# A change to a kernel

A Trainium2 kernel in raw Bass. Each change is traced through the code before it is run; then its result is given, and at the end why.

## The inputs

From the reference program:

~~~python
kernel_name = 'mk_adaln_ffn_d1_seqx_r4_f74301'
_drawn_inputs = setup_inputs
def setup_inputs(seed: int=0):
    np.random.seed(seed)
    _w = jnp.asarray
    def _rec_inputs():
        import jax
        import jax.numpy as jnp
        _rk = jax.random.key(seed)
        x = -1.394e-06 + 0.9999 * jax.random.normal(jax.random.fold_in(_rk, 1), (16, 256, 512), jnp.float32)
        _lenS = 256 - jax.random.randint(jax.random.fold_in(_rk, 7), (16,), 0, max(1, 256 // 4) + 1, jnp.int32)
        _lenS2 = 256 - jax.random.randint(jax.random.fold_in(_rk, 8), (16,), 0, max(1, 256 // 4) + 1, jnp.int32)
        cond_2048 = -0.00499425 + 1.0058 * jax.random.normal(jax.random.fold_in(_rk, 11), (16, 512), jnp.float32)
        return (x, cond_2048)
    x, cond_2048 = _rec_inputs()
    def _L0_cond_setup():
        import jax, jax.numpy as jnp
        import numpy as np
        B, T, D = (16, 128, 512)
        key = jax.random.key(seed)
        k0, k1, k2, k3 = jax.random.split(key, 4)
        scale = 1.0 / np.sqrt(D)
        return {'initial_state': jax.random.normal(k0, (B, D), jnp.float32), 'inputs': jax.random.normal(k1, (B, T, D), jnp.float32), 'W_ih': jax.random.normal(k2, (D, 3 * D), jnp.float32) * scale, 'W_hh': jax.random.normal(k3, (D, 3 * D), jnp.float32) * scale, 'b_ih': jnp.zeros((3 * D,), jnp.float32), 'b_hh': jnp.zeros((3 * D,), jnp.float32)}
    _L0_cond_all = _L0_cond_setup()
    _L0_cond_in = {k: v for k, v in _L0_cond_all.items() if k in ('W_ih', 'W_hh', 'b_ih', 'b_hh')}
    del _L0_cond_all
    def _L0_ffn_setup():
        import jax, jax.numpy as jnp
        import numpy as np
        IN_F, OUT_F = (512, 512)
        N_EXPERTS, RANK, TOP_K = (8, 128, 2)
        key = jax.random.key(seed)
        k_x, k_r, k_a, k_b = jax.random.split(key, 4)
        hidden_states = jax.random.normal(k_x, (4, 1024, IN_F), dtype=jnp.float32)
        router_w = jax.random.normal(k_r, (IN_F, N_EXPERTS), dtype=jnp.float32) * IN_F ** (-0.5)
        Wa = jax.random.normal(k_a, (N_EXPERTS, IN_F, RANK), dtype=jnp.float32) * IN_F ** (-0.5)
        Wb = jax.random.normal(k_b, (N_EXPERTS, RANK, OUT_F), dtype=jnp.float32) * RANK ** (-0.5)
        return {'hidden_states': hidden_states, 'router_w': router_w, 'Wa': Wa, 'Wb': Wb}
    _L0_ffn_all = _L0_ffn_setup()
    _L0_ffn_in = {k: v for k, v in _L0_ffn_all.items() if k in ('router_w', 'Wa', 'Wb')}
    del _L0_ffn_all
    return {'x': x, 'cond_2048': cond_2048, 'L0_cond_W_ih': _L0_cond_in['W_ih'], 'L0_cond_W_hh': _L0_cond_in['W_hh'], 'L0_cond_b_ih': _L0_cond_in['b_ih'], 'L0_cond_b_hh': _L0_cond_in['b_hh'], 'L0_ffn_router_w': _L0_ffn_in['router_w'], 'L0_ffn_Wa': _L0_ffn_in['Wa'], 'L0_ffn_Wb': _L0_ffn_in['Wb']}
def setup_inputs(seed=0):
    import zlib
    import numpy as np
    out = dict(_drawn_inputs(seed))
    spreads = {'L0_cond_b_ih': (0.0, 0.1), 'L0_cond_b_hh': (0.0, 0.1)}
    factors = {}
    for name, (base, spread) in spreads.items():
        noise = np.random.default_rng([zlib.crc32(name.encode()), seed]).standard_normal(out[name].shape)
        drawn = base * np.exp(spread * noise) if base else spread * noise
        out[name] = jnp.asarray(drawn.astype(out[name].dtype))
    for name, factor in factors.items():
        out[name] = (out[name] * factor).astype(out[name].dtype)
    return out
~~~

## The kernel

This version passes the check below. Parts that the changes do not touch are left out, as marked.

~~~python
from contextlib import ExitStack
import concourse.bass as bass
from concourse import mybir
F32 = mybir.dt.float32
F16 = mybir.dt.float16
U32 = mybir.dt.uint32
ALU = mybir.AluOpType
ACT = mybir.ActivationFunctionType
P = 128
PART_SCALE = 128.0
PROD_SCALE = PART_SCALE * PART_SCALE
TERMS = ((0, 0), (0, 1), (1, 0))
NORM_FLOOR = 1e-12
HN, RG, ZG = 0, 1, 2
def wait(eng, sem, value):
    if value > 0:
        eng.wait_ge(sem, value)
def gru_moe_kernel(nc, x, cond, W_ih, W_hh, b_ih, b_hh, router_w, Wa, Wb, out):
    B, T, D = x.shape
    NE, _, R = Wa.shape
    K = D // P
    S = P // B
    NB = T // S
    assert B * 2 == 32 and R == P and D == K * P and K == 4 and NE == S == 8
    x_blocks = x.rearrange("b (n t) d -> n t b d", t=S)
    out_blocks = out.rearrange("b (n t) d -> n t b d", t=S)
    with ExitStack() as ctx:
        def sb(name, shape, dt=F32):
            return ctx.enter_context(nc.sbuf_tensor(name, shape, dt))
        def ps(name, shape):
            return ctx.enter_context(nc.psum_tensor(name, shape, F32))
        def sem(name):
            return ctx.enter_context(nc.semaphore(name))
        HH_STAGES = 2
        whh32 = sb("whh32", [P, HH_STAGES, 3, K, P])
        wih32 = sb("wih32", [P, K, 3, D])
        ih_place = wih32[:, :, :, :].rearrange("p k g n -> p (k g n)")
        hh_place = whh32[:, :, :, :, :].rearrange("p k g j c -> p (k g j c)")
        wb32 = ih_place[:, 0:NE * D].rearrange("p (e n) -> p e n", e=NE)
        wa32 = [place[:, n0:n0 + 2 * NE * R].rearrange("p (k e r) -> p k e r", k=2, e=NE)[:, k, :, :]
                for place, n0 in ((ih_place, NE * D), (hh_place, 0)) for k in range(2)]
# ... lines 42 to 45 left out
        wa = sb("wa", [P, 2, K, NE, R], F16)
        wb = sb("wb", [P, 2, NE, D], F16)
# ... lines 48 to 64 left out
        XIN, XS = 5, 3
        cond_sb = sb("cond_sb", [P, P])
# ... lines 67 to 72 left out
        HB = 3
# ... lines 74 to 102 left out
        acc = sb("acc", [P, D])
        outb = sb("outb", [P, D])
        gates = [ps(f"gates{i}", [P, 4 * P]) for i in range(2)]
        pairs = [ps(f"pairs{i}", [P, 4 * P]) for i in range(2)]
        nbank = ps("nbank", [P, 4 * P])
        ybank = ps("ybank", [P, 4 * P])
        obank = ps("obank", [P, 4 * P])
        rbank = ps("rbank", [P, 4 * P])
        consts_ready = sem("consts_ready")
        cond_loaded = sem("cond_loaded")
        bias_loaded = sem("bias_loaded")
        bias_step = sem("bias_step")
        whh_loaded = [sem(f"whh{k}_loaded") for k in range(K)]
        wih_loaded = [sem(f"wih{k}_loaded") for k in range(K)]
        wa_loaded, wb_loaded, rw_loaded = sem("wa_loaded"), sem("wb_loaded"), sem("rw_loaded")
        hi_split = sem("hi_split")
        weights_split = sem("weights_split")
# ... lines 120 to 127 left out
        seeded = sem("seeded")
        gi_done = sem("gi_done")
        gi_ready = sem("gi_ready")
# ... lines 131 to 133 left out
        z_turned = sem("z_turned")
# ... lines 135 to 143 left out
        both_parts_ready = sem("both_parts_ready")
# ... lines 145 to 157 left out
        ylo_ready = sem("ylo_ready")
        o_done = sem("o_done")
        acc_done = sem("acc_done")
        out_sent = sem("out_sent")
        N_CONST = 18
        SQ_STEPS, TOP_STEPS, RN_STEPS, COMB_STEPS = 2, 2, 2, 4
        DOWN, UP, ADD = S + 4, S + 5, S + 5
        AHEAD = 4
        SPLITS = []
        def split_ih(k):
            for g in range(2):
                src = wih32[:, k, g, :].rearrange("p (j c) -> p j c", j=K)
                parts = [wx[:, p, k, :, g * P:(g + 1) * P] for p in range(2)]
                SPLITS.append((wih_loaded[k], 16, src, parts[0], [(src, parts[0], parts[1])]))
            rows = wih32[:, k, 2, :].rearrange("p (j m c) -> p j m c", m=K, c=32)
            cols = [win[:, p, k, :, :].rearrange("p m (j c) -> p j m c", c=32) for p in range(2)]
            low = [(rows[:, :, m, :], cols[0][:, :, m, :], cols[1][:, :, m, :]) for m in range(K)]
            SPLITS.append((wih_loaded[k], 16, rows, cols[0], low))
        def split_hh(k):
            for g, col in ((0, RG), (1, ZG), (2, HN)):
                src = whh32[:, k % HH_STAGES, g, :, :]
                parts = [whh[:, p, k, :, col * P:(col + 1) * P] for p in range(2)]
                SPLITS.append((whh_loaded[k], 16, src, parts[0], [(src, parts[0], parts[1])]))
        for k in (0, 2, 1, 3):
            split_ih(k)
        N_IH_SPLITS = len(SPLITS)
        split_hh(0)
        split_hh(1)
        GI_AT = len(SPLITS)
        split_hh(2)
        split_hh(3)
        N_GRU_SPLITS = len(SPLITS)
        SPLITS.append((rw_loaded, 16 * K, rw32[:, :, :], rw[:, 0, :, :],
                       [(rw32[:, :, :], rw[:, 0, :, :], rw[:, 1, :, :])]))
        for e in range(0, NE, 2):
            SPLITS.append((wb_loaded, 16, wb32[:, e:e + 2, :], wb[:, 0, e:e + 2, :],
                           [(wb32[:, e:e + 2, :], wb[:, 0, e:e + 2, :], wb[:, 1, e:e + 2, :])]))
        for k in range(K):
            SPLITS.append((wa_loaded, 16 * K * K, wa32[k], wa[:, 0, k, :, :],
                           [(wa32[k], wa[:, 0, k, :, :], wa[:, 1, k, :, :])]))
        def splits_before(n):
            return sum(len(SPLITS[i][4]) for i in range(n))
        LATE_SPLITS = [[N_GRU_SPLITS + n for n in ns] for ns in ([], [0], [1], [2], [3], [4, 5], [6], [7, 8])]
        X_AT = 6
        def past(n):
            return n // S % HB
        block = ctx.enter_context(nc.Block())
        @block.sync
        def _(sp):
            def load_x(b):
                wait(sp, acc_done, (b - XIN) * NE + 1)
                sp.dma_start(xin[:, b % XIN, :], x_blocks[b]).then_inc(xin_loaded[b % 2], 16)
            def turn_x(b):
                sp.wait_ge(xlo_ready, b + 1)
                wait(sp, pair_done, S // 2 * (b - XS + 1))
                wait(sp, gi_done, K * (b - XS + 1))
                for part in range(2):
                    sp.dma_start_transpose(xs[:, b % XS, part, :, :], xh[:, b % 2, part, :]).then_inc(x_turned[b % 2], 16)
            def store(f):
                sp.wait_ge(acc_done, (f + 1) * NE)
                sp.dma_start(out_blocks[f], outb[:, :]).then_inc(out_sent, 16)
            def load_ih(k):
                sp.dma_start(wih32[:, k, :, :].rearrange("p g n -> p (g n)"), W_ih[k * P:(k + 1) * P, :]
                             ).then_inc(wih_loaded[k], 16)
            def load_hh(k):
                if k >= HH_STAGES:
                    sp.wait_ge(weights_split, splits_before(N_IH_SPLITS + 3 * (k - HH_STAGES + 1)))
                sp.dma_start(whh32[:, k % HH_STAGES, :, :, :].rearrange("p g j c -> p (g j c)"),
                             W_hh.rearrange("(j k c) n -> k j c n", j=K, k=K)[k]).then_inc(whh_loaded[k], 16)
            load_x(0)
            load_x(1)
            load_ih(0)
            load_ih(1)
            sp.wait_ge(consts_ready, 2)
            for j in range(K):
                for tile, vector in ((bias_h, b_hh), (bias_i, b_ih)):
                    sp.dma_start(tile[32 * j:32 * j + 2, :, :],
                                 vector.rearrange("(o g j c) -> j o g c", o=1, g=3, j=K)[j].broadcast_to([2, 3, P])
                                 ).then_inc(bias_loaded, 16)
                n0 = 2 * D + j * P
                sp.dma_start(bias_n[32 * j:32 * j + K, :], b_ih[n0:n0 + P].rearrange("(m c) -> m c", c=32)
                             ).then_inc(bias_loaded, 16)
                sp.dma_start(cond_sb[32 * j:32 * j + B, :], cond[:, j * P:(j + 1) * P]).then_inc(cond_loaded, 16)
            turn_x(0)
            turn_x(1)
            load_x(2)
            load_hh(1)
            load_x(3)
            for k in range(K):
                sp.dma_start(rw32[:, k, :], router_w.rearrange("(j k c) e -> k j c e", j=K, k=K)[k]
                             ).then_inc(rw_loaded, 16)
            load_hh(2)
            load_hh(3)
            turn_x(2)
            sp.wait_ge(weights_split, splits_before(N_GRU_SPLITS))
            sp.dma_start(wb32, Wb.rearrange("e r n -> r e n")).then_inc(wb_loaded, 16)
            for k in range(K):
                for j in range(K):
                    d0 = j * P + k * 32
                    sp.dma_start(wa32[k][32 * j:32 * j + 32, :, :],
                                 Wa[:, d0:d0 + 32, :].rearrange("e p r -> p e r")).then_inc(wa_loaded, 16)
            for i in range(NB + 2):
                if i >= 2:
# ... lines 261 to 263 left out
                if i + 3 < NB:
                    turn_x(i + 3)
            sp.wait_ge(out_sent, 16 * NB)
        @block.gpsimd
        def _(pool):
            nc.gpsimd.memset(cond_sb[:, :], 0.0).then_inc(consts_ready, 1)
            nc.gpsimd.memset(bias_h[:, :, :], 0.0)
            nc.gpsimd.memset(bias_i[:, :, :], 0.0)
# ... lines 272 to 280 left out
            nc.gpsimd.memset(step_rows[:, 1:2], 1.0).then_inc(consts_ready, 1)
            pool.wait_ge(consts_ready, 10)
            for j in range(K):
                own = slice(32 * j, 32 * j + B)
                nc.gpsimd.memset(low_row[32 * j:32 * j + 1, :], 0.0)
                nc.gpsimd.memset(step_rows[own, 0:1], 1.0).then_inc(consts_ready, 1)
                nc.gpsimd.memset(step_rows[own, 1:2], 0.0).then_inc(consts_ready, 1)
            def split_x(b):
                pool.wait_ge(xhi_ready, b + 1)
                pool.wait_ge(x_scaled, b - 2)
                pool.wait_ge(both_parts_ready, 2 * ((b - 3) * S + X_AT + 3))
                nc.gpsimd.tensor_tensor(xh[:, b % 2, 1, :], x128[:, :], xh[:, b % 2, 0, :], ALU.subtract
                                        ).then_inc(xlo_ready, 1)
            def add_squares(f):
                pool.wait_ge(sq_ready, f + 1)
                nc.gpsimd.tensor_tensor(sq2[:, :], sq[:, 0:2 * P], sq[:, 2 * P:4 * P], ALU.add).then_inc(sq_step, 1)
                pool.wait_ge(sq_step, f * SQ_STEPS + 1)
                wait(pool, ssum_done, f)
                nc.gpsimd.tensor_tensor(sqs[:, :], sq2[:, 0:P], sq2[:, P:2 * P], ALU.add).then_inc(sq_step, 1)
            def invert_norm(f):
                r0, most = f * RN_STEPS, NORM_FLOOR * PROD_SCALE
                pool.wait_ge(ssum_read, f + 1)
                nc.gpsimd.tensor_scalar(normf[:, :], ssum[:, :], PROD_SCALE, most * most, ALU.mult, ALU.max
                                        ).then_inc(rnorm_step, 1)
                pool.wait_ge(rnorm_step, r0 + 1)
                wait(pool, wt_ready, f)
                nc.gpsimd.tensor_tensor(rnorm[:, :], normf[:, :], root_pow[:, :], ALU.pow).then_inc(rnorm_step, 1)
            def gaps(f):
                pool.wait_ge(top_step, f * TOP_STEPS + 1)
                wait(pool, wt_ready, f)
                nc.gpsimd.tensor_tensor(gap[:, 0:1], top[:, 0:1], top[:, 1:2], ALU.subtract).then_inc(gap_ready, 1)
                nc.gpsimd.tensor_tensor(gap[:, 1:2], top[:, 1:2], top[:, 0:1], ALU.subtract).then_inc(gap_ready, 1)
                pool.wait_ge(top_step, (f + 1) * TOP_STEPS)
                nc.gpsimd.tensor_copy(top_no[:, :], top_at[:, :]).then_inc(gap_ready, 1)
            def combine(f):
# ... lines 316 to 320 left out
                for t in range(2):
                    nc.gpsimd.tensor_scalar(pick[:, t, :], expert_no[:, :], top_no[:, t:t + 1], wts[:, t:t + 1],
                                            ALU.is_equal, ALU.mult).then_inc(comb_step, 1)
                pool.wait_ge(comb_step, c0 + 3)
                wait(pool, acc_done, f * NE)
                nc.gpsimd.tensor_tensor(comb[:, :], pick[:, 0, :], pick[:, 1, :], ALU.add).then_inc(comb_step, 1)
            if NB > 3:
# ... lines 328 to 334 left out
                    split_x(f + 4)
        @block.scalar
        def _(act):
            for k in (2, 3):
                act.dma_start(wih32[:, k, :, :].rearrange("p g n -> p (g n)"), W_ih[k * P:(k + 1) * P, :]
                              ).then_inc(wih_loaded[k], 16)
            act.dma_start(whh32[:, 0, :, :, :].rearrange("p g j c -> p (g j c)"),
                          W_hh.rearrange("(j k c) n -> k j c n", j=K, k=K)[0]).then_inc(whh_loaded[0], 16)
            def split_weights(n):
                loaded, count, src, hi, _ = SPLITS[n]
                act.wait_ge(loaded, count)
                nc.scalar.activation(hi, src, ACT.Copy, scale=PART_SCALE).then_inc(hi_split, 1)
            def split_x(b):
                act.wait_ge(xin_loaded[b % 2], 16 * (b // 2 + 1))
                wait(act, x_turned[b % 2], 32 * (b // 2))
                nc.scalar.activation(xh[:, b % 2, 0, :], xin[:, b % XIN, :], ACT.Copy, scale=PART_SCALE
                                     ).then_inc(xhi_ready, 1)
            def scale_x(b):
                wait(act, xlo_ready, b)
                nc.scalar.activation(x128[:, :], xin[:, b % XIN, :], ACT.Copy, scale=PART_SCALE).then_inc(x_scaled, 1)
            def seed(n):
                q = n % 2
                act.wait_ge(pair_done, n // 2 + 1)
                wait(act, z_turned, n - 1)
                nc.scalar.activation(gates[n % 2][:, 0:3 * P], pairs[n // 2 % 2][:, 0:3 * P], ACT.Copy,
                                     scale=step_rows[:, q:q + 1]).then_inc(seeded, 1)
            def add_gi_bias(b, m):
                act.wait_ge(gi_done, K * b + m + 1)
                nc.scalar.activation(gi_n[:, b % 2, m, :], nbank[:, 0:P], ACT.Identity,
                                     bias=bias_n_scaled[:, m:m + 1]).then_inc(gi_ready, 1)
            def copy_high(n):
                act.wait_ge(hhi_ready, n + 2)
                nc.scalar.activation(hparts[:, past(n), :, n % S, 0:B], st[:, :, 0:B], ACT.Copy
                                     ).then_inc(both_parts_ready, 1)
            def gru_step(n):
                act.wait_ge(rh_summed, n + 1)
                nc.scalar.activation(rr[:, :], pre[:, RG, :, :].rearrange("p k b -> p (k b)"), ACT.Sigmoid,
                                     scale=1 / PROD_SCALE).then_inc(r_ready, 1)
                act.wait_ge(z_summed, n + 1)
                zpre = pre[:, ZG, :, :].rearrange("p k b -> p (k b)")
                nc.scalar.activation(zz[:, :, :].rearrange("p k b -> p (k b)"), zpre, ACT.Sigmoid,
                                     scale=1 / PROD_SCALE).then_inc(z_ready, 1)
                nc.scalar.activation(omz[:, :], zpre, ACT.Sigmoid, scale=-1 / PROD_SCALE)
                act.wait_ge(npre_ready, n + 1)
                nc.scalar.activation(nn[:, :], npre[:, :, :].rearrange("p k b -> p (k b)"), ACT.Tanh,
                                     scale=1 / PROD_SCALE).then_inc(n_ready, 1)
            def square(f):
                wait(act, sq_step, (f - 1) * SQ_STEPS + 1)
                act.wait_ge(h_ready, (f + 1) * S + 1)
                nc.scalar.activation(sq[:, :], hist[:, f % HB, :, :, :].rearrange("p k s b -> p (k s b)"), ACT.Square
                                     ).then_inc(sq_ready, 1)
            def gather_states(f, part):
                act.wait_ge(both_parts_ready, 2 * ((f + 1) * S + 1))
                wait(act, logits_done, f)
                nc.scalar.activation(hf[:, part, :, :].rearrange("p k (s b) -> p (k s) b", b=B),
                                     hparts[:, f % HB, :, :, part * B:(part + 1) * B].rearrange(
                                         "p k s b -> p (k s) b"), ACT.Copy).then_inc(hf_ready, 1)
            def read_norm(f):
                act.wait_ge(ssum_done, f + 1)
                nc.scalar.activation(ssum[:, :], rbank[:, NE:NE + 1], ACT.Copy).then_inc(ssum_read, 1)
            def weigh(f):
                act.wait_ge(rnorm_step, (f + 1) * RN_STEPS)
                act.wait_ge(gap_ready, 3 * f + 2)
                wait(act, comb_step, f * COMB_STEPS)
                nc.scalar.activation(wt[:, :], gap[:, :], ACT.Sigmoid, scale=rnorm[:, :]).then_inc(wt_ready, 1)
            def split_y(m):
                act.wait_ge(y_done, m + 1)
                wait(act, o_done, m - 1)
                nc.scalar.activation(y[:, m % 2, 0, :], ybank[:, 0:P], ACT.Copy, scale=1 / PART_SCALE
                                     ).then_inc(yhi_ready, 1)
            def beside(n):
                i, s = n // S, n % S
                if 0 <= n - DOWN < T:
                    split_y(n - DOWN)
                if n + 2 < T:
                    seed(n + 2)
                if s == 0 and 1 <= i <= NB:
                    square(i - 1)
                if s in (1, 2) and 1 <= i <= NB:
                    gather_states(i - 1, s - 1)
                if s == 4 and 1 <= i <= NB:
                    weigh(i - 1)
                if s % 2 and i + 1 < NB:
                    add_gi_bias(i + 1, s // 2)
                if s == 1 and 1 <= i <= NB:
                    read_norm(i - 1)
                if s == X_AT and i + 3 < NB:
                    split_x(i + 3)
                if s == X_AT + 1 and i + 3 < NB:
                    scale_x(i + 3)
                if i == 0:
                    for w in LATE_SPLITS[s]:
                        split_weights(w)
            act.wait_ge(consts_ready, 4)
            nc.scalar.activation(table_use[:, :], ones[:, :], ACT.Sigmoid)
            split_x(0)
            split_x(1)
            for n in range(N_GRU_SPLITS):
                if n == GI_AT:
                    act.wait_ge(bias_step, 2)
                    for m in range(K):
                        add_gi_bias(0, m)
                split_weights(n)
            split_x(2)
            copy_high(-1)
            act.wait_ge(consts_ready, N_CONST)
            act.wait_ge(primed, 2)
            seed(0)
            seed(1)
            for n in range(T):
                gru_step(n)
                copy_high(n)
                beside(n)
            for n in range(T, T + ADD):
                beside(n)
        @block.vector
        def _(dve):
            def split_x(b):
                dve.wait_ge(xhi_ready, b + 1)
                nc.vector.scalar_tensor_tensor(out=xh[:, b % 2, 1, :], in0=xin[:, b % XIN, :], scalar=PART_SCALE,
                                               in1=xh[:, b % 2, 0, :], op0=ALU.mult, op1=ALU.subtract
                                               ).then_inc(xlo_ready, 1)
            def split_weights(n):
                dve.wait_ge(hi_split, n + 1)
                for src, hi, lo in SPLITS[n][4]:
                    nc.vector.scalar_tensor_tensor(out=lo, in0=src, scalar=PART_SCALE, in1=hi, op0=ALU.mult,
                                                   op1=ALU.subtract).then_inc(weights_split, 1)
            def prepare_bias():
                dve.wait_ge(bias_loaded, 16 * 3 * K)
                nc.vector.transpose(bias_n_turned[:, :], bias_n[:, :]).then_inc(bias_step, 1)
                dve.wait_ge(bias_step, 1)
                nc.vector.tensor_scalar(bias_n_scaled[:, :], bias_n_turned[:, 0:K], PROD_SCALE, None, ALU.mult
                                        ).then_inc(bias_step, 1)
                nc.vector.tensor_tensor(bias_s[:, RG:ZG + 1, :], bias_h[:, 0:2, :], bias_i[:, 0:2, :], ALU.add
                                        ).then_inc(bias_step, 1)
                nc.vector.tensor_copy(bias_s[:, HN, :], bias_h[:, 2, :]).then_inc(bias_step, 1)
                dve.wait_ge(bias_step, 4)
                nc.vector.tensor_scalar(bias_hi[:, :, :], bias_s[:, :, :], PART_SCALE, None, ALU.mult
                                        ).then_inc(bias_step, 1)
                dve.wait_ge(bias_step, 5)
                dve.wait_ge(consts_ready, N_CONST)
                nc.vector.tensor_scalar(bias_own[:, :, :], bias_hi[:, :, :], low_row[:, :], None, ALU.mult
                                        ).then_inc(bias_step, 1)
                dve.wait_ge(bias_step, 6)
                nc.vector.scalar_tensor_tensor(out=bias_row[:, :, :].rearrange("p g c -> p (g c)"),
                                               in0=bias_s[:, :, :].rearrange("p g c -> p (g c)"), scalar=PART_SCALE,
                                               in1=bias_own[:, :, :].rearrange("p g c -> p (g c)"),
                                               op0=ALU.mult, op1=ALU.subtract).then_inc(bias_step, 1)
            def high_low(n):
                dve.wait_ge(h_ready, n + 2)
                nc.vector.tensor_tensor(hparts[:, past(n), :, n % S, B:2 * B], hist[:, past(n), :, n % S, :],
                                        st[:, :, 0:B], ALU.subtract).then_inc(both_parts_ready, 1)
            def prepare_state():
                dve.wait_ge(cond_loaded, 16 * K)
                nc.vector.transpose(cond_t[:, :, :].rearrange("p k c -> p (k c)"), cond_sb[:, :]).then_inc(cond_turned, 1)
                dve.wait_ge(cond_turned, 1)
                nc.vector.tensor_scalar(hist[:, past(-1), :, S - 1, :], cond_t[:, :, 0:B], PART_SCALE, None, ALU.mult
                                        ).then_inc(h_ready, 1)
                dve.wait_ge(h_ready, 1)
                dve.wait_ge(primed, 2)
                nc.vector.tensor_copy(st[:, :, 0:B], hist[:, past(-1), :, S - 1, :]).then_inc(hhi_ready, 1)
                dve.wait_ge(hhi_ready, 1)
                high_low(-1)
            def gru_step(n):
                g = gates[n % 2]
                dve.wait_ge(gates_done, n + 1)
                nc.vector.transpose(tr[:, 0:2 * K, :].rearrange("p k c -> p (k c)"), g[:, 0:2 * P]
                                    ).then_inc(rh_turned, 1)
                dve.wait_ge(rh_turned, n + 1)
                nc.vector.tensor_tensor(pre[:, 0:2, :, :].rearrange("p g k b -> p (g k) b"), tr[:, 0:2 * K, 0:B],
                                        tr[:, 0:2 * K, B:2 * B], ALU.add).then_inc(rh_summed, 1)
                nc.vector.transpose(tr[:, 2 * K:3 * K, :].rearrange("p k c -> p (k c)"), g[:, 2 * P:3 * P]
                                    ).then_inc(z_turned, 1)
                dve.wait_ge(z_turned, n + 1)
                nc.vector.tensor_tensor(pre[:, ZG, :, :], tr[:, 2 * K:3 * K, 0:B], tr[:, 2 * K:3 * K, B:2 * B],
                                        ALU.add).then_inc(z_summed, 1)
                dve.wait_ge(r_ready, n + 1)
                nc.vector.tensor_tensor(rhn[:, :, :].rearrange("p k b -> p (k b)"), rr[:, :],
                                        pre[:, HN, :, :].rearrange("p k b -> p (k b)"), ALU.mult).then_inc(rhn_ready, 1)
                if n % S == 0:
                    dve.wait_ge(gi_ready, K * (n // S + 1))
                dve.wait_ge(rhn_ready, n + 1)
                nc.vector.tensor_tensor(npre[:, :, :], rhn[:, :, :], gi_n[:, n // S % 2, :, n % S * B:(n % S + 1) * B],
                                        ALU.add).then_inc(npre_ready, 1)
                dve.wait_ge(z_ready, n + 1)
                nc.vector.tensor_tensor(v[:, :, :], zz[:, :, :], hist[:, past(n - 1), :, (n - 1) % S, :], ALU.mult)
                dve.wait_ge(n_ready, n + 1)
                nc.vector.scalar_tensor_tensor(out=u[:, :], in0=nn[:, :], scalar=PART_SCALE, in1=omz[:, :],
                                               op0=ALU.mult, op1=ALU.mult).then_inc(u_ready, 1)
                dve.wait_ge(u_ready, n + 1)
                uu = u[:, :].rearrange("p (k b) -> p k b", b=B)
                nc.vector.tensor_tensor(st[:, :, 0:B], uu, v[:, :, :], ALU.add).then_inc(hhi_ready, 1)
                nc.vector.tensor_tensor(hist[:, past(n), :, n % S, :], uu, v[:, :, :], ALU.add).then_inc(h_ready, 1)
                high_low(n)
            def rank_experts(f):
                dve.wait_ge(logits_done, f + 1)
                wait(dve, gap_ready, 3 * f)
                nc.vector.max(top[:, :], rbank[:, 0:NE]).then_inc(top_step, 1)
                dve.wait_ge(top_step, f * TOP_STEPS + 1)
                nc.vector.max_index(top_at[:, :], top[:, :], rbank[:, 0:NE]).then_inc(top_step, 1)
            def split_y(m):
                dve.wait_ge(yhi_ready, m + 1)
                nc.vector.scalar_tensor_tensor(out=y[:, m % 2, 1, :], in0=ybank[:, 0:P], scalar=1 / PART_SCALE,
                                               in1=y[:, m % 2, 0, :], op0=ALU.mult, op1=ALU.subtract
                                               ).then_inc(ylo_ready, 1)
            def add_expert(m):
                f, e = m // NE, m % NE
                dve.wait_ge(o_done, m + 1)
                if e == 0:
                    dve.wait_ge(comb_step, (f + 1) * COMB_STEPS)
                if e == NE - 1:
                    wait(dve, out_sent, 16 * f)
                wait(dve, acc_done, m)
                nc.vector.scalar_tensor_tensor(out=(outb if e == NE - 1 else acc)[:, :], in0=obank[:, :],
                                               scalar=comb[:, e:e + 1],
                                               in1=(xin[:, f % XIN, :] if e == 0 else acc[:, :]),
                                               op0=ALU.mult, op1=ALU.add).then_inc(acc_done, 1)
            def beside(n):
                i, s = n // S, n % S
                if 0 <= n - ADD < T:
                    add_expert(n - ADD)
                if 0 <= n - DOWN < T:
                    split_y(n - DOWN)
                if s == 3 and 1 <= i <= NB:
                    rank_experts(i - 1)
                if i == 0:
                    for w in LATE_SPLITS[s]:
                        split_weights(w)
            split_x(0)
            split_x(1)
            prepare_bias()
            for n in range(N_GRU_SPLITS):
                if n == N_IH_SPLITS:
                    prepare_state()
                split_weights(n)
            split_x(2)
            for n in range(T):
                gru_step(n)
                beside(n)
            for n in range(T, T + ADD):
                beside(n)
        @block.tensor
        def _(pe):
            def turned(b, k, part):
                return xs[:, b % XS, part, k, :]
            def pair_part(p, half):
                bank, b, t0 = pairs[p % 2], 2 * p // S, 2 * p % S * B
                if half == 0:
                    wait(pe, seeded, 2 * (p - 1))
                    for j in range(K):
                        rows = slice(32 * j, 32 * j + 2)
                        nc.tensor.matmul(bank[32 * j:32 * j + 32, 0:3 * P], scale_rows[rows, :],
                                         bias_row[rows, :, :].rearrange("p g c -> p (g c)"), start=True, stop=False,
                                         skip_group_check=True, tile_position=(32 * j, 32 * j))
                    pe.wait_ge(x_turned[b % 2], 32 * (b // 2 + 1))
                for k in (2 * half, 2 * half + 1):
                    for ph, pw in TERMS:
                        for j in range(K):
                            mm = nc.tensor.matmul(bank[32 * j:32 * j + 32, P:3 * P], turned(b, k, ph)[:, t0:t0 + 2 * B],
                                                  wx[:, pw, k, j, :], start=False, stop=(k == K - 1),
                                                  skip_group_check=True)
                if half:
                    mm.then_inc(pair_done, 1)
# ... lines 598 to 607 left out
            def state_part(n):
# ... lines 609 to 617 left out
                for k in range(K):
                    for j in range(K):
                        mm = nc.tensor.matmul(g[32 * j:32 * j + 32, 0:3 * P], prior[:, k, :], whh[:, 0, k, j, :],
                                              start=False, stop=(k == K - 1), skip_group_check=True)
                mm.then_inc(gates_done, 1)
            def logits(f):
                pe.wait_ge(hf_ready, 2 * (f + 1))
                wait(pe, top_step, f * TOP_STEPS)
                pe.wait_ge(ssum_read, f + 1)
                n = 0
                for k in range(K):
                    for ph, pw in TERMS:
                        mm = nc.tensor.matmul(rbank[:, 0:NE], hf[:, ph, k, :], rw[:, pw, k, :], start=(n == 0),
                                              stop=(n == 3 * K - 1), skip_group_check=True)
                        n += 1
                mm.then_inc(logits_done, 1)
            def sum_squares(f):
                pe.wait_ge(sq_step, (f + 1) * SQ_STEPS)
                wait(pe, top_step, f * TOP_STEPS)
                nc.tensor.matmul(rbank[:, NE:NE + 1], sqs[:, :], ones[:, :], start=True, stop=True,
                                 skip_group_check=True).then_inc(ssum_done, 1)
            def expert_down(m):
                f, e = m // NE, m % NE
                wait(pe, ylo_ready, m)
                if e == 0:
                    pe.wait_ge(both_parts_ready, 2 * ((f + 1) * S + 1))
                n = 0
                for k in range(K):
                    for ph, pw in TERMS:
                        mm = nc.tensor.matmul(ybank[:, 0:P], wa[:, pw, k, e, :],
                                              hparts[:, f % HB, k, :, ph * B:(ph + 1) * B],
                                              start=(n == 0), stop=(n == 3 * K - 1))
                        n += 1
                mm.then_inc(y_done, 1)
            def expert_up(m):
                pe.wait_ge(ylo_ready, m + 1)
                wait(pe, acc_done, m)
                for n, (ph, pw) in enumerate(TERMS):
                    mm = nc.tensor.matmul(obank[:, :], y[:, m % 2, ph, :], wb[:, pw, m % NE, :],
                                          start=(n == 0), stop=(n == 2))
                mm.then_inc(o_done, 1)
            def beside(n):
                i, s = n // S, n % S
                if 0 <= n - DOWN < T:
                    expert_down(n - DOWN)
                if i + 1 < NB:
                    n_part(i + 1, s // 2, s % 2)
                if 0 <= n - UP < T:
                    expert_up(n - UP)
                if n + AHEAD < T:
                    pair_part((n + AHEAD) // 2, n % 2)
                if s == 1 and 1 <= i <= NB:
                    sum_squares(i - 1)
                if s == 3 and 1 <= i <= NB:
                    logits(i - 1)
            pe.wait_ge(consts_ready, N_CONST)
            zeros = st[:, :, :].rearrange("p k c -> p (k c)")
            for g in gates:
                for c in range(3):
                    mm = nc.tensor.matmul(g[:, c * P:(c + 1) * P], zeros, zeros, start=(c == 0), stop=(c == 2),
                                          skip_group_check=True)
                mm.then_inc(primed, 1)
            pe.wait_ge(bias_step, 7)
            pe.wait_ge(weights_split, splits_before(N_IH_SPLITS))
            for m in range(K):
                n_part(0, m, 0)
                n_part(0, m, 1)
            for p in range(AHEAD // 2):
                pair_part(p, 0)
                pair_part(p, 1)
            pe.wait_ge(weights_split, splits_before(N_GRU_SPLITS))
            for n in range(T):
                if n == S:
                    pe.wait_ge(weights_split, splits_before(len(SPLITS)))
                state_part(n)
                beside(n)
            for n in range(T, T + ADD):
                beside(n)
_INS = ['x', 'cond_2048', 'L0_cond_W_ih', 'L0_cond_W_hh', 'L0_cond_b_ih', 'L0_cond_b_hh', 'L0_ffn_router_w',
        'L0_ffn_Wa', 'L0_ffn_Wb']
def kernel(**inputs):
    import numpy as np
    import concourse.bacc as bacc
    from concourse.bass_utils import run_bass_kernel_spmd
    nc = bacc.Bacc("TRN2", target_bir_lowering=False, num_devices=1)
    arrays, args = {}, []
    for name in _INS:
        a = np.ascontiguousarray(inputs[name])
        arrays[f"in_{name}"] = a
        args.append(nc.dram_tensor(f"in_{name}", a.shape, mybir.dt.from_np(a.dtype), kind="ExternalInput").ap())
    shape = inputs['x'].shape
    args.append(nc.dram_tensor("out_0", shape, F32, kind="ExternalOutput").ap())
    gru_moe_kernel(nc, *args)
    return run_bass_kernel_spmd(nc, [arrays], core_ids=[0]).results[0]["out_0"]
~~~

## The check

Each version is built for the chip and then run in the instruction-level simulator with its race detector on. The run must end, and the outputs must be finite and agree with the reference within bounds. A version can fail by a data race, a semaphore race, a deadlock, NaN or inf, wrong values, a read of memory that it has not written, or a refusal by the build. The simulator fills memory that was never written with NaN and refuses most reads of bytes that still belong to an earlier tile.

## Change 1, to the kernel above

~~~diff
--- before.py
+++ after.py
@@ -21,6 +21,8 @@
     K = D // P
     S = P // B
     NB = T // S
+    DOWN, UP, ADD = S + 4, S + 5, S + 5
+    AHEAD = 4
     assert B * 2 == 32 and R == P and D == K * P and K == 4 and NE == S == 8
     x_blocks = x.rearrange("b (n t) d -> n t b d", t=S)
     out_blocks = out.rearrange("b (n t) d -> n t b d", t=S)
@@ -31,8 +33,7 @@
             return ctx.enter_context(nc.psum_tensor(name, shape, F32))
         def sem(name):
             return ctx.enter_context(nc.semaphore(name))
-        HH_STAGES = 2
-        whh32 = sb("whh32", [P, HH_STAGES, 3, K, P])
+        whh32 = sb("whh32", [P, K, 3, K, P])
         wih32 = sb("wih32", [P, K, 3, D])
         ih_place = wih32[:, :, :, :].rearrange("p k g n -> p (k g n)")
         hh_place = whh32[:, :, :, :, :].rearrange("p k g j c -> p (k g j c)")
@@ -108,6 +109,12 @@
         ybank = ps("ybank", [P, 4 * P])
         obank = ps("obank", [P, 4 * P])
         rbank = ps("rbank", [P, 4 * P])
+        LAST = T - DOWN
+        last_y, last_o = [ybank, nbank], [obank] + pairs + gates
+        def y_at(m):
+            return ybank if m < LAST else last_y[(m - LAST) % 2]
+        def o_at(m):
+            return obank if m < LAST else last_o[(m - LAST) % len(last_o)]
         consts_ready = sem("consts_ready")
         cond_loaded = sem("cond_loaded")
         bias_loaded = sem("bias_loaded")
@@ -161,8 +168,6 @@
         out_sent = sem("out_sent")
         N_CONST = 18
         SQ_STEPS, TOP_STEPS, RN_STEPS, COMB_STEPS = 2, 2, 2, 4
-        DOWN, UP, ADD = S + 4, S + 5, S + 5
-        AHEAD = 4
         SPLITS = []
         def split_ih(k):
             for g in range(2):
@@ -175,29 +180,28 @@
             SPLITS.append((wih_loaded[k], 16, rows, cols[0], low))
         def split_hh(k):
             for g, col in ((0, RG), (1, ZG), (2, HN)):
-                src = whh32[:, k % HH_STAGES, g, :, :]
+                src = whh32[:, k, g, :, :]
                 parts = [whh[:, p, k, :, col * P:(col + 1) * P] for p in range(2)]
                 SPLITS.append((whh_loaded[k], 16, src, parts[0], [(src, parts[0], parts[1])]))
         for k in (0, 2, 1, 3):
             split_ih(k)
         N_IH_SPLITS = len(SPLITS)
-        split_hh(0)
-        split_hh(1)
-        GI_AT = len(SPLITS)
-        split_hh(2)
-        split_hh(3)
+        for k in (0, 1, 2, 3):
+            split_hh(k)
         N_GRU_SPLITS = len(SPLITS)
         SPLITS.append((rw_loaded, 16 * K, rw32[:, :, :], rw[:, 0, :, :],
                        [(rw32[:, :, :], rw[:, 0, :, :], rw[:, 1, :, :])]))
-        for e in range(0, NE, 2):
-            SPLITS.append((wb_loaded, 16, wb32[:, e:e + 2, :], wb[:, 0, e:e + 2, :],
-                           [(wb32[:, e:e + 2, :], wb[:, 0, e:e + 2, :], wb[:, 1, e:e + 2, :])]))
-        for k in range(K):
-            SPLITS.append((wa_loaded, 16 * K * K, wa32[k], wa[:, 0, k, :, :],
-                           [(wa32[k], wa[:, 0, k, :, :], wa[:, 1, k, :, :])]))
+        for half in range(2):
+            for e in range(half * NE // 2, (half + 1) * NE // 2):
+                SPLITS.append((wb_loaded, 16, wb32[:, e, :], wb[:, 0, e, :], [(wb32[:, e, :], wb[:, 0, e, :], wb[:, 1, e, :])]))
+            for k in range(K):
+                src = wa32[k][:, half * NE // 2:(half + 1) * NE // 2, :]
+                parts = [wa[:, p, k, half * NE // 2:(half + 1) * NE // 2, :] for p in range(2)]
+                SPLITS.append((wa_loaded, 16 * K * K, src, parts[0], [(src, parts[0], parts[1])]))
         def splits_before(n):
             return sum(len(SPLITS[i][4]) for i in range(n))
-        LATE_SPLITS = [[N_GRU_SPLITS + n for n in ns] for ns in ([], [0], [1], [2], [3], [4, 5], [6], [7, 8])]
+        LATE_SPLITS = [[N_GRU_SPLITS + n for n in ns] for ns in (
+            [], [], [], [0, 1], [2, 3], [4], [5, 6], [7, 8], [9, 10], [11, 12], [13, 14], [15, 16])]
         X_AT = 6
         def past(n):
             return n // S % HB
@@ -220,16 +224,14 @@
                 sp.dma_start(wih32[:, k, :, :].rearrange("p g n -> p (g n)"), W_ih[k * P:(k + 1) * P, :]
                              ).then_inc(wih_loaded[k], 16)
             def load_hh(k):
-                if k >= HH_STAGES:
-                    sp.wait_ge(weights_split, splits_before(N_IH_SPLITS + 3 * (k - HH_STAGES + 1)))
-                sp.dma_start(whh32[:, k % HH_STAGES, :, :, :].rearrange("p g j c -> p (g j c)"),
+                sp.dma_start(whh32[:, k, :, :, :].rearrange("p g j c -> p (g j c)"),
                              W_hh.rearrange("(j k c) n -> k j c n", j=K, k=K)[k]).then_inc(whh_loaded[k], 16)
             load_x(0)
-            load_x(1)
             load_ih(0)
             load_ih(1)
             sp.wait_ge(consts_ready, 2)
             for j in range(K):
+                sp.dma_start(cond_sb[32 * j:32 * j + B, :], cond[:, j * P:(j + 1) * P]).then_inc(cond_loaded, 16)
                 for tile, vector in ((bias_h, b_hh), (bias_i, b_ih)):
                     sp.dma_start(tile[32 * j:32 * j + 2, :, :],
                                  vector.rearrange("(o g j c) -> j o g c", o=1, g=3, j=K)[j].broadcast_to([2, 3, P])
@@ -237,20 +239,20 @@
                 n0 = 2 * D + j * P
                 sp.dma_start(bias_n[32 * j:32 * j + K, :], b_ih[n0:n0 + P].rearrange("(m c) -> m c", c=32)
                              ).then_inc(bias_loaded, 16)
-                sp.dma_start(cond_sb[32 * j:32 * j + B, :], cond[:, j * P:(j + 1) * P]).then_inc(cond_loaded, 16)
             turn_x(0)
-            turn_x(1)
-            load_x(2)
-            load_hh(1)
-            load_x(3)
+            load_x(1)
+            load_hh(2)
+            load_hh(3)
             for k in range(K):
                 sp.dma_start(rw32[:, k, :], router_w.rearrange("(j k c) e -> k j c e", j=K, k=K)[k]
                              ).then_inc(rw_loaded, 16)
-            load_hh(2)
-            load_hh(3)
+            load_x(2)
+            load_x(3)
+            turn_x(1)
+            sp.wait_ge(weights_split, splits_before(N_IH_SPLITS))
+            sp.dma_start(wb32, Wb.rearrange("e r n -> r e n")).then_inc(wb_loaded, 16)
             turn_x(2)
             sp.wait_ge(weights_split, splits_before(N_GRU_SPLITS))
-            sp.dma_start(wb32, Wb.rearrange("e r n -> r e n")).then_inc(wb_loaded, 16)
             for k in range(K):
                 for j in range(K):
                     d0 = j * P + k * 32
@@ -293,6 +295,8 @@
                                         ).then_inc(xlo_ready, 1)
             def add_squares(f):
                 pool.wait_ge(sq_ready, f + 1)
+                if f + 1 < NB:
+                    pool.wait_ge(both_parts_ready, 2 * ((f + 1) * S + 3))
                 nc.gpsimd.tensor_tensor(sq2[:, :], sq[:, 0:2 * P], sq[:, 2 * P:4 * P], ALU.add).then_inc(sq_step, 1)
                 pool.wait_ge(sq_step, f * SQ_STEPS + 1)
                 wait(pool, ssum_done, f)
@@ -338,8 +342,9 @@
             for k in (2, 3):
                 act.dma_start(wih32[:, k, :, :].rearrange("p g n -> p (g n)"), W_ih[k * P:(k + 1) * P, :]
                               ).then_inc(wih_loaded[k], 16)
-            act.dma_start(whh32[:, 0, :, :, :].rearrange("p g j c -> p (g j c)"),
-                          W_hh.rearrange("(j k c) n -> k j c n", j=K, k=K)[0]).then_inc(whh_loaded[0], 16)
+            for k in (0, 1):
+                act.dma_start(whh32[:, k, :, :, :].rearrange("p g j c -> p (g j c)"),
+                              W_hh.rearrange("(j k c) n -> k j c n", j=K, k=K)[k]).then_inc(whh_loaded[k], 16)
             def split_weights(n):
                 loaded, count, src, hi, _ = SPLITS[n]
                 act.wait_ge(loaded, count)
@@ -400,7 +405,7 @@
             def split_y(m):
                 act.wait_ge(y_done, m + 1)
                 wait(act, o_done, m - 1)
-                nc.scalar.activation(y[:, m % 2, 0, :], ybank[:, 0:P], ACT.Copy, scale=1 / PART_SCALE
+                nc.scalar.activation(y[:, m % 2, 0, :], y_at(m)[:, 0:P], ACT.Copy, scale=1 / PART_SCALE
                                      ).then_inc(yhi_ready, 1)
             def beside(n):
                 i, s = n // S, n % S
@@ -416,37 +421,46 @@
                     weigh(i - 1)
                 if s % 2 and i + 1 < NB:
                     add_gi_bias(i + 1, s // 2)
-                if s == 1 and 1 <= i <= NB:
+                if s == 2 and 1 <= i <= NB:
                     read_norm(i - 1)
                 if s == X_AT and i + 3 < NB:
                     split_x(i + 3)
-                if s == X_AT + 1 and i + 3 < NB:
                     scale_x(i + 3)
-                if i == 0:
-                    for w in LATE_SPLITS[s]:
+                if n < len(LATE_SPLITS):
+                    for w in LATE_SPLITS[n]:
                         split_weights(w)
+            def last_experts():
+                square(NB - 1)
+                for m in range(LAST, T):
+                    split_y(m)
+                    if m in (LAST, LAST + 1):
+                        gather_states(NB - 1, m - LAST)
+                    if m == LAST + 2:
+                        read_norm(NB - 1)
+                    if m == LAST + 4:
+                        weigh(NB - 1)
             act.wait_ge(consts_ready, 4)
             nc.scalar.activation(table_use[:, :], ones[:, :], ACT.Sigmoid)
             split_x(0)
-            split_x(1)
             for n in range(N_GRU_SPLITS):
-                if n == GI_AT:
+                if n == N_IH_SPLITS:
+                    split_x(1)
+                if n == N_IH_SPLITS + 3:
                     act.wait_ge(bias_step, 2)
                     for m in range(K):
                         add_gi_bias(0, m)
                 split_weights(n)
-            split_x(2)
             copy_high(-1)
             act.wait_ge(consts_ready, N_CONST)
             act.wait_ge(primed, 2)
             seed(0)
             seed(1)
+            split_x(2)
             for n in range(T):
                 gru_step(n)
                 copy_high(n)
                 beside(n)
-            for n in range(T, T + ADD):
-                beside(n)
+            last_experts()
         @block.vector
         def _(dve):
             def split_x(b):
@@ -534,7 +548,7 @@
                 nc.vector.max_index(top_at[:, :], top[:, :], rbank[:, 0:NE]).then_inc(top_step, 1)
             def split_y(m):
                 dve.wait_ge(yhi_ready, m + 1)
-                nc.vector.scalar_tensor_tensor(out=y[:, m % 2, 1, :], in0=ybank[:, 0:P], scalar=1 / PART_SCALE,
+                nc.vector.scalar_tensor_tensor(out=y[:, m % 2, 1, :], in0=y_at(m)[:, 0:P], scalar=1 / PART_SCALE,
                                                in1=y[:, m % 2, 0, :], op0=ALU.mult, op1=ALU.subtract
                                                ).then_inc(ylo_ready, 1)
             def add_expert(m):
@@ -545,7 +559,7 @@
                 if e == NE - 1:
                     wait(dve, out_sent, 16 * f)
                 wait(dve, acc_done, m)
-                nc.vector.scalar_tensor_tensor(out=(outb if e == NE - 1 else acc)[:, :], in0=obank[:, :],
+                nc.vector.scalar_tensor_tensor(out=(outb if e == NE - 1 else acc)[:, :], in0=o_at(m)[:, :],
                                                scalar=comb[:, e:e + 1],
                                                in1=(xin[:, f % XIN, :] if e == 0 else acc[:, :]),
                                                op0=ALU.mult, op1=ALU.add).then_inc(acc_done, 1)
@@ -557,22 +571,29 @@
                     split_y(n - DOWN)
                 if s == 3 and 1 <= i <= NB:
                     rank_experts(i - 1)
-                if i == 0:
-                    for w in LATE_SPLITS[s]:
+                if n < len(LATE_SPLITS):
+                    for w in LATE_SPLITS[n]:
                         split_weights(w)
+            def last_experts():
+                for m in range(LAST, T):
+                    split_y(m)
+                    add_expert(m - 1)
+                    if m == LAST + 3:
+                        rank_experts(NB - 1)
+                add_expert(T - 1)
             split_x(0)
-            split_x(1)
-            prepare_bias()
             for n in range(N_GRU_SPLITS):
                 if n == N_IH_SPLITS:
+                    prepare_bias()
+                    split_x(1)
                     prepare_state()
                 split_weights(n)
-            split_x(2)
             for n in range(T):
                 gru_step(n)
                 beside(n)
-            for n in range(T, T + ADD):
-                beside(n)
+                if n == 0:
+                    split_x(2)
+            last_experts()
         @block.tensor
         def _(pe):
             def turned(b, k, part):
@@ -638,22 +659,30 @@
                                  skip_group_check=True).then_inc(ssum_done, 1)
             def expert_down(m):
                 f, e = m // NE, m % NE
-                wait(pe, ylo_ready, m)
+                wait(pe, ylo_ready, m if m <= LAST else m - 1)
+                if m == LAST + 1:
+                    pe.wait_ge(gi_ready, K * NB)
                 if e == 0:
                     pe.wait_ge(both_parts_ready, 2 * ((f + 1) * S + 1))
                 n = 0
                 for k in range(K):
                     for ph, pw in TERMS:
-                        mm = nc.tensor.matmul(ybank[:, 0:P], wa[:, pw, k, e, :],
+                        mm = nc.tensor.matmul(y_at(m)[:, 0:P], wa[:, pw, k, e, :],
                                               hparts[:, f % HB, k, :, ph * B:(ph + 1) * B],
                                               start=(n == 0), stop=(n == 3 * K - 1))
                         n += 1
                 mm.then_inc(y_done, 1)
             def expert_up(m):
                 pe.wait_ge(ylo_ready, m + 1)
-                wait(pe, acc_done, m)
+                if m <= LAST:
+                    wait(pe, acc_done, m)
+                elif m < LAST + len(last_o):
+                    pe.wait_ge(seeded, T)
+                    pe.wait_ge(z_turned, T)
+                else:
+                    pe.wait_ge(acc_done, m - len(last_o) + 1)
                 for n, (ph, pw) in enumerate(TERMS):
-                    mm = nc.tensor.matmul(obank[:, :], y[:, m % 2, ph, :], wb[:, pw, m % NE, :],
+                    mm = nc.tensor.matmul(o_at(m)[:, :], y[:, m % 2, ph, :], wb[:, pw, m % NE, :],
                                           start=(n == 0), stop=(n == 2))
                 mm.then_inc(o_done, 1)
             def beside(n):
@@ -666,10 +695,20 @@
                     expert_up(n - UP)
                 if n + AHEAD < T:
                     pair_part((n + AHEAD) // 2, n % 2)
-                if s == 1 and 1 <= i <= NB:
+                if s == 2 and 1 <= i <= NB:
                     sum_squares(i - 1)
                 if s == 3 and 1 <= i <= NB:
                     logits(i - 1)
+            def last_experts():
+                expert_down(LAST)
+                expert_down(LAST + 1)
+                for m in range(LAST - 1, T):
+                    expert_up(m)
+                    if m + 3 < T:
+                        expert_down(m + 3)
+                    if m == LAST + 1:
+                        sum_squares(NB - 1)
+                        logits(NB - 1)
             pe.wait_ge(consts_ready, N_CONST)
             zeros = st[:, :, :].rearrange("p k c -> p (k c)")
             for g in gates:
@@ -687,12 +726,11 @@
                 pair_part(p, 1)
             pe.wait_ge(weights_split, splits_before(N_GRU_SPLITS))
             for n in range(T):
-                if n == S:
+                if n == DOWN:
                     pe.wait_ge(weights_split, splits_before(len(SPLITS)))
                 state_part(n)
                 beside(n)
-            for n in range(T, T + ADD):
-                beside(n)
+            last_experts()
 _INS = ['x', 'cond_2048', 'L0_cond_W_ih', 'L0_cond_W_hh', 'L0_cond_b_ih', 'L0_cond_b_hh', 'L0_ffn_router_w',
         'L0_ffn_Wa', 'L0_ffn_Wb']
 def kernel(**inputs):
~~~

### Trace

1. Hunks in order.
- DOWN, UP, ADD, AHEAD move up.
- `whh32` grows from 2 to K=4 stages, so `hh_place` grows.
- `y_at`/`o_at` spread the tail experts over ybank/nbank and over obank, pairs and gates.
- SPLITS: hh sources lose the modulo; wb/wa splits are cut finer; LATE_SPLITS has 12 rows.
- SP: `load_hh` loses its wait. load_x(1) moves behind turn_x(0); load_x(2) and load_x(3) move ahead of turn_x(1); wb load and cond loads move.
- Pool: `add_squares` gains a wait on both_parts_ready.
- ACT: issues whh 0 and 1; split_x(1), split_x(2), read_norm and scale_x move; `last_experts` is new.
- DVE: prepare_bias, split_x(1), split_x(2) move; `last_experts` is new; banks come from y_at/o_at.
- PE: waits in expert_down/up change, sum_squares moves to s==2, the late-split wait moves from n==8 to n==12, and a tail is added.

2. Stage space. Each whh32 stage is 3*4*128*4 = 6144 bytes per partition, so the growth is 12288 bytes. Many allocations are left out, so no total can be formed.

3. Do the aliases clash? `ih_place` has 6144 elements: wb32 takes 0..4095, wa32[0], wa32[1] take 4096..6143. The wb DMA now waits `splits_before(N_IH_SPLITS)`. DVE's low splits each wait hi_split, so ACT and DVE are both finished with wih32 there. wa32[2], wa32[3] use elements 0..2047 of hh_place, in stages 0 and 1, and their DMA waits for N_GRU_SPLITS. Each whh stage is now written by one DMA only, so the removed wait in `load_hh` guarded nothing that remains.

4. SPLITS count: 1 for rw, plus 2*(4+4) = 16, gives indices 0..16. LATE_SPLITS lists 0..16 once each, ending at n=11. Is rw ready for logits(0) at n=8+3=11, before the new wait at n==12? rw splits at n=3 on both ACT and DVE. logits waits hf_ready 2, from ACT gathers that follow its n=3 work and wait both_parts_ready 18, whose DVE part comes from high_low after the rw split on the FIFO DVE queue. expert_down(0) is at n=12, behind the full wait. That holds.

5. Start-up order on SP:
load_x(0); load_ih(0), (1); cond and bias; `turn_x(0)`, which waits xlo_ready 1; load_x(1); load_hh(2), load_hh(3); four rw DMAs; load_x(2); load_x(3); `turn_x(1)`.
x(b) increments `xin_loaded[b % 2]`: x0 and x2 use semaphore 0, x1 and x3 use semaphore 1.
Semaphore 0: before load_x(2), turn_x(0) waited xlo_ready 1, which follows xhi_ready 1, which follows ACT's wait of xin_loaded[0] >= 16. x0 has landed before x2 is issued, so its count is clean.

6. Semaphore 1: what stands between load_x(1) and load_x(3)? load_x has only `wait(sp, acc_done, (b - XIN) * NE + 1)`; for b=3 that is -15, so nothing is emitted. load_hh has no wait any more, and the rw loads have none. load_x(2) computes -23, none again. So both DMAs can be in flight, each adding 16 to xin_loaded[1]. Before the change, turn_x(1), with `sp.wait_ge(xlo_ready, b + 1)` = 2, stood before load_x(3) and proved x1 had landed; now it stands after.

7. The consumer is ACT split_x(1): `act.wait_ge(xin_loaded[b % 2], 16 * (b // 2 + 1))` = 16. It is issued after 12 ih splits, and nothing else in its path waits for x1. Two DMAs can supply up to 32, so 16 can be made of parts of x1 and parts of x3. Does issue on one SP queue order them? The Trainium skill's DMA page says completion is not FIFO per issuing engine, and that two DMAs in flight sharing one semaphore let a wait pass before the first has landed. Different destinations (slots 1 and 3 of xin) do not help. The wait does not identify x1's completion. ACT's split_x(1) and, behind it, DVE's read of xin slot 1 are both exposed.

8. Can another semaphore save it? DVE split_x(1) waits only xhi_ready 2. ACT's wait sits behind wih loads on other semaphores, none of which follows x1. No edge from x1's completion to load_x(3) exists.

9. Deadlock in start-up? PE primes after consts_ready 18; prepare_state waits primed 2; PE then waits bias_step 7 and the ih splits. ACT's add_gi_bias at split 15 waits for gi, which needs turn_x(0) and those splits, already available. turn_x(2) needs split_x(2), done on DVE after step 0 and on ACT after seed(1), whose x_turned[0] >= 32 comes from turn_x(0). wa loads follow and ACT reaches their first split at n=6. No cycle shows. n_part, state_part are partly left out and are not judged.

10. Norm path. sum_squares and read_norm both sit at s==2, logits at s==3 waiting ssum_read. add_squares(f) waits both_parts_ready for step (f+1)*8+1, which precedes PE's sum_squares at (f+1)*8+2. scale_x(3) waits xlo_ready 3, met by DVE's split_x(2) after step 0. No loop is formed.

11. Tail, with T=256, LAST=244. The loop ends at expert_down(243), expert_up(242). down(244) uses ybank after ylo_ready 244; down(245) uses nbank after gi_ready K*NB; down(246) reuses ybank after ylo_ready 245. up(244) takes obank after acc_done 244; 245..248 take pairs and gates after seeded 256 and z_turned 256; up(249) takes obank after acc_done 245. The y slots are kept by o_done m-1.

12. Tail progress: logits(31) follows up(245) and down(248), and needs read_norm after split_y(246), which needs o_done 245 from up(244). rank_experts comes at m=247, weigh at m=248, and add_expert(248) only at m=249. It advances. combine is partly left out.

13. Weighing. The tail and aliases are closed by printed waits. The unclosed place is xin_loaded[1]: x1 and x3 unordered, a wait for 16 that either one's increments can meet. It exists on every schedule as a missing edge and is met early. Stale data in xin slot 1 would be a consequence of it. The forecast is a semaphore race at split_x(1)'s wait; the remaining doubts are whether the detector orders same-queue DMAs, and the unknown SBUF total.

Verdict before the run: it fails with a semaphore race (chance of passing: 8 in 100).

### Result

The version failed with a semaphore race.

~~~text
SemaphoreRace: Activation (I-1379) waits for semaphore $118 xin1_loaded >= 16, which can be met by SP (I-75) (incremented it to 16) and also by SP (I-83) (incremented it to 32): on hardware the wait may pass after either.
~~~

## Trying a fix

Steps 6 and 7 found this fault: xin1_loaded is xin_loaded[1], I-1379 is the wait in ACT's split_x(1), and I-75 and I-83 are load_x(1) and load_x(3). The repair must prove x1 landed before load_x(3); turn_x(1) supplies that proof.

~~~diff
--- before.py
+++ after.py
@@ -248,6 +248,6 @@
                              ).then_inc(rw_loaded, 16)
             load_x(2)
+            turn_x(1)
             load_x(3)
-            turn_x(1)
             sp.wait_ge(weights_split, splits_before(N_IH_SPLITS))
             sp.dma_start(wb32, Wb.rearrange("e r n -> r e n")).then_inc(wb_loaded, 16)
~~~

turn_x(1) waits xlo_ready 2, behind DVE's wait of xhi_ready 2 and ACT's wait of xin_loaded[1] >= 16, so x3's increment comes after the racing wait. The new order adds no circle: split_x(1) needs only x1, and x3 is first read at step 6. No count or space total changes. The remaining risk is a second fault in the tail or in left-out lines that the early stop hid. Chance of passing: 85 in 100.

The patched version passed the check.

The run confirms that the race is gone and that no second fault shows in the simulator; the patched version was not run on a chip. The patch cures: a real edge now precedes x3's load. It gives up that load's overlap with x1's. "The repair must prove x1 landed" is too strong: a separate semaphore for x3, in `load_x` and ACT's `split_x`, would also cure.

## Why change 1 failed

The deciding rule is the one step 7 takes from the Trainium skill's page "DMA: Bandwidth & Descriptors": two DMAs in flight on one semaphore let a wait pass early, and the issuing engine gives no completion order. Before the change `turn_x(1)` stood ahead of `load_x(3)` and kept x3's increments behind ACT's wait. In the failing version a chip could split and transpose an x1 that has only partly landed; not run on a chip.

The trace in hindsight. The forecast was right. Steps 6 and 7 decided it. Step 3 is false in "Each whh stage is now written by one DMA only": each stage has one W_hh DMA, but the eight DMAs of `wa32[2]` and `wa32[3]` also write stages 0 and 1, as that step had said just before. The wait it names, for N_GRU_SPLITS, orders them. The result settles both doubts of step 13: the detector does not take same-queue issue as ordering these increments, and the build found space. Steps 9 and 12 did not judge the left-out parts of `n_part`, `state_part` and `combine`; the pass of the patched version, not step 9 or 12, shows that no deadlock remains in the simulator.

To carry over. When loads are reordered on a queue and alternate between two semaphores, check for each pair sharing one, where the consumer's wait asks for the earlier load's count alone and not for the total of both, that an emitted wait stands before the later load and follows either the consumer's wait on the earlier load or the earlier load's full count; a wait helper that drops non-positive values gives none.
